# A change to a kernel

A Trainium2 kernel in raw Bass. Each change is traced through the code before it is run; then its result is given, and at the end why.

## The inputs

From the reference program:

~~~python
kernel_name = 'mk_early_fusion_d2_tok_img1024_r4_dbd7f9'
~~~

The reference program's inputs, by name, type and shape:

~~~text
x: float32 [16, 96, 96, 3]
txt: float32 [16, 77, 256]
L0_tok_W_proj: float32 [256, 768]
L0_tok_b_proj: float32 [256]
L0_tok_pos_emb: float32 [36, 256]
L0_attn_qkv_w: float32 [256, 768]
L0_attn_qkv_b: float32 [768]
L0_attn_out_w: float32 [256, 256]
L0_attn_out_b: float32 [256]
L0_ffn_up: float32 [8, 512, 256]
L0_ffn_gate: float32 [8, 512, 256]
L0_ffn_down: float32 [8, 256, 512]
L0_ffn_router: float32 [8, 256]
L0_ffn_w_up_s: float32 [512, 256]
L0_ffn_w_gate_s: float32 [512, 256]
L0_ffn_w_down_s: float32 [256, 512]
L1_attn_in_proj_w: float32 [512, 256]
L1_attn_in_proj_b: float32 [512]
L1_attn_conv_w: float32 [256, 1, 4]
L1_attn_conv_b: float32 [256]
L1_attn_x_proj_w: float32 [96, 256]
L1_attn_x_proj_b: float32 [96]
L1_attn_dt_proj_w: float32 [256, 64]
L1_attn_dt_proj_b: float32 [256]
L1_attn_A_log: float32 [1, 16]
L1_attn_D_param: float32 [256]
L1_attn_out_proj_w: float32 [256, 256]
L1_attn_out_proj_b: float32 [256]
L1_attn_skip_proj_w: float32 [256, 256]
L1_attn_skip_proj_b: float32 [256]
L1_ffn_clip_x: float32 [1]
L1_ffn_clip_down: float32 [1]
L1_ffn_w_gate: float32 [704, 256]
L1_ffn_w_up: float32 [704, 256]
L1_ffn_w_down: float32 [256, 704]
~~~

## The kernel

This version passes the check below. Parts that the changes do not touch are left out, as marked.

~~~python
from contextlib import ExitStack
import numpy as np
import concourse.bass as bass
from concourse import mybir
F32 = mybir.dt.float32
BF16 = mybir.dt.bfloat16
I32 = mybir.dt.int32
ALU = mybir.AluOpType
ACT = mybir.ActivationFunctionType
AX = mybir.AxisListType
P = 128
B, IMG, TXT, D = 16, 36, 77, 256
S = IMG + TXT
SROWS = S // 16 * 16
ATTN_LOADS = 9
T = B * S
KT = D // P
PATCH = 768
PK = PATCH // P
HEADS, HD = 16, 16
QUADS = HEADS // 4
HT8 = P // HD
EXPERTS, HID = 8, 512
HT = HID // P
EPS = 1e-5
LN_OPS, LN_VAR = 11, 7
CHOICE_OPS = 6
WORK = 9472
NEG = -1e30
UP, GATE, DOWN, EW = 0, KT * HID, 2 * KT * HID, 2 * KT * HID + HT * D
STATES, TAPS, RANK = 16, 4, 64
GB = 2
GROUPS = B // GB
N = GB * S
CHUNKS = STATES // 2
FFN, FT, FP = 704, 8, 88
# ... lines 37 to 47 stand in the diff
TAIL_SEQS = 4
EARLY_SEQS, LAST_SEQS = slice(0, B - GB), slice(B - GB, B)
FG = 4
ETILE = 128
ETILES = (T + EXPERTS * (ETILE - 1)) // ETILE
SLOTS = ETILES * ETILE
C_ID, C_MQ, C_MK, C_UP = 0, 128, 128 + S, 128 + 2 * S
C_REP = C_UP + S
C_E8 = C_REP + 32
C_K128 = C_E8 + EXPERTS
NK128 = (T + ETILE - 1) // ETILE
C_TILE = C_K128 + NK128
C_RES = C_TILE + ETILES
C_RES8 = C_RES + EXPERTS * B
NCONST = C_RES8 + EXPERTS
class Seq:
    def __init__(self, eng, sem, base=0):
        self.eng, self.sem, self.base, self.n = eng, sem, base, 0
    def done(self, instruction):
        instruction.then_inc(self.sem, 1)
        self.n += 1
    def wait(self):
        self.eng.wait_ge(self.sem, self.base + self.n)
    def step(self, instruction):
        self.done(instruction)
        self.wait()
def build(nc, a, out):
    ctx = ExitStack()
    with ctx:
        def sb(name, shape, dt=F32):
            return ctx.enter_context(nc.sbuf_tensor(name, shape, dt))
        def sem(name):
            return ctx.enter_context(nc.semaphore(name))
        ps = ctx.enter_context(nc.psum_tensor("ps", [P, 8, 512], F32))
        resid = sb("resid", [S, B, D])
        const = sb("const", [P, NCONST])
        identb = sb("identb", [P, P], BF16)
        mask_q = sb("mask_q", [S, S], BF16)
        mask_k = sb("mask_k", [S, S], BF16)
        ones2 = sb("ones2", [2, P])
        ones = ones2[0:1, :]
        onesf = sb("onesf", [P, P])
        round_at = sb("round_at", [P, 2])
        stats = sb("stats", [S, B, 6])
        lnt = sb("lnt", [S, 6, B])
        mean = sb("mean", [S, B])
        rstd = sb("rstd", [S, B])
        shift = sb("shift", [S, B])
        arena = sb("arena", [P, EXPERTS * EW])
        work = sb("work", [P, WORK])
        ident = const[:, C_ID:C_ID + P]
        def psb(bank):
            return ps[:, bank, :].bitcast(BF16)
        def decay_ps(n):
            return ps[:, 4 + n, 0:KT * N].rearrange("p (q s) -> p q s", s=S)
        def view(store, at, shape, parts=P):
            n = int(np.prod(shape))
            v = store[0:parts, at:at + n]
            if len(shape) > 1:
                names = "abcd"[:len(shape)]
                v = v.rearrange(f"p ({' '.join(names)}) -> p {' '.join(names)}", **{k: s for k, s in zip(names[1:], shape[1:])})
            return v
        class Place:
            def __init__(self, store, at=0):
                self.store, self.at = store, at
            def take(self, shape, parts=P):
                v = view(self.store, self.at, shape, parts)
                self.at += int(np.prod(shape))
                assert self.at <= self.store.shape[1], self.at
                return v
        pl = Place(arena)
        patches = pl.take((PK, B * IMG))
        tok_w = pl.take((PK, D))
        tok_bias = pl.take((KT,))
        pos = pl.take((KT, IMG))
        tokT = pl.take((KT, B * IMG))
        pl = Place(work)
        qk_w = pl.take((KT, 2 * KT, P))
        qk_b = pl.take((2 * KT,))
        v_w = pl.take((KT, D))
# ... lines 128 to 201 left out
        skip_w = pl.take((KT, D))
        outskip_b = pl.take((D,), 2)
# ... lines 204 to 209 left out
        xn3 = [pl.take((D,), S) for _ in range(GB)]
        x3T = [pl.take((KT, N)) for _ in range(2)]
        xpad = pl.take((KT, GB, TAPS - 1 + S))
# ... lines 213 to 283 left out
        xn3_ready, x3T_ps, x3T_ready, xin_ps, res_ps = sem("xn3_ready"), sem("x3T_ps"), sem("x3T_ready"), sem("xin_ps"), sem("res_ps")
# ... lines 285 to 308 left out
        def _(sp):
# ... lines 310 to 319 left out
            for dst, name in ((v_b, "v_b"), (o_b, "o_b")):
                sp.dma_start(dst[0:SROWS], a[name].broadcast_to([SROWS, D])).then_inc(attn_in, 16)
                sp.dma_start(dst[SROWS:S], a[name]).then_inc(attn_in, 16)
            for c, name in enumerate(("clip_x", "clip_h")):
                sp.dma_start(clips[:, c:c + 1], a[name].broadcast_to([P, 1])).then_inc(clip_in, 16)
# ... lines 325 to 327 left out
            sp.dma_start(slots_in.rearrange("(t p) d -> p t d", p=P),
                         zero.unsqueeze(1).broadcast_to([P, ETILES, D])).then_inc(slots_zeroed, 16)
# ... lines 330 to 345 left out
            for dst, name in ((in_w, "in_w"), (in_b, "in_b"), (conv_w, "conv_w"), (conv_b, "conv_b"), (rank_w, "rank_w"),
                              (rank_b, "rank_b"), (bc_w, "bc_w"), (bc_b, "bc_b"), (dt_w, "dt_w"), (dt_b, "dt_b"),
                              (d_par, "d_par"), (out_w, "out_w"), (skip_w, "skip_w"), (outskip_b, "outskip_b")):
                sp.dma_start(dst, a[name]).then_inc(ssm_in, 16)
            sp.dma_start(raw_d, a["f_down"]).then_inc(ffn_d_in, 16)
            sp.dma_start(a_neg, a["a_log"].broadcast_to([P, STATES])).then_inc(ssm_in, 16)
# ... lines 352 to 358 left out
            for g in range(GROUPS):
# ... lines 360 to 365 left out
                sp.dma_start(c_all[par], c_rows[par].unsqueeze(0).broadcast_to([P, STATES, N])).then_inc(c_in[par], 16)
# ... lines 367 to 371 left out
        def pool_attention(pool):
            def spread_keys(b):
                pool.wait_ge(qk_ready, b + 1)
                pool.tensor_tensor(kz, qkT[:, KT:2 * KT, :].unsqueeze(2).broadcast_to([P, KT, 2, S]),
                                   head_mask.unsqueeze(1).unsqueeze(3).broadcast_to([P, KT, 2, S]), ALU.mult).then_inc(kz_ready, 1)
            def spread_queries(b):
                pool.tensor_tensor(qz, qkT[:, 0:KT, :].unsqueeze(2).broadcast_to([P, KT, 2, S]),
                                   head_mask.unsqueeze(1).unsqueeze(3).broadcast_to([P, KT, 2, S]), ALU.mult).then_inc(qz_ready, 1)
# ... lines 380 to 401 left out
        def pool_ssm(pool):
# ... lines 403 to 410 left out
            def step(g, par, c_loads, more=True):
                for c in range(CHUNKS):
# ... lines 413 to 422 left out
                    pool.tensor_tensor(read[kp], state[kp], c_all[par][:, 2 * c:2 * c + 2, :].unsqueeze(2).broadcast_to([P, 2, KT, N]), ALU.mult)\
# ... lines 424 to 438 left out
        def _(pool):
# ... lines 440 to 443 left out
            pool.memset(ones2[:, :], 1.0).then_inc(pool_set, 1)
# ... lines 445 to 605 left out
        def act_ssm(act):
            def turn(g, par):
                act.wait_ge(x3T_ps, g + 1)
                act.activation(x3T[par], ps[:, 0, 0:KT * N].rearrange("p (k s) -> p k s", k=KT), ACT.Copy).then_inc(x3T_ready, 1)
            def normalise(g):
                for r in range(GB):
                    b = GB * g + r
                    act.activation(xn3[r], resid[:, b, :], ACT.Identity, bias=shift[:, bass.ds(b, 1)],
                                   scale=rstd[:, bass.ds(b, 1)]).then_inc(xn3_ready, 1)
            def pad(g):
                act.wait_ge(xin_ps, g + 1)
                for m in range(KT):
                    act.activation(xpad[:, m, :, TAPS - 1:], ps[:, 1, m * N:(m + 1) * N].rearrange("p (b s) -> p b s", b=GB),
# ... lines 619 to 648 left out
            def decays(g, c, par, first=False):
# ... lines 650 to 652 left out
                for n in range(2):
                    if not first:
                        act.wait_ge(state_ready, 2 * k + n + 1)
                    act.activation(decay_ps(n)[:, :, 1:], delta[par].rearrange("p k (b s) -> p (k b) s", b=GB)[:, :, 1:],
                                   ACT.Exp, scale=a_neg[:, 2 * c + n:2 * c + n + 1]).then_inc(decay_ready, 1)
            def step(g, par, more=True, before=True, turn_next=True):
                for c in range(CHUNKS):
# ... lines 660 to 665 left out
                    if more:
                        if c == AT_SILU:
                            silus(g + 1, 1 - par)
                        if c == AT_RANK_OUT:
                            projections(g + 1, 1 - par)
                        if c == AT_SOFTPLUS:
# ... lines 672 to 733 left out
        def dve_tokens(dve):
# ... lines 735 to 744 left out
            for m in range(KT):
                for c in range(2):
                    dve.wait_ge(tok_ps, 2 * m + c + 1)
                    h = B // 2 * IMG
                    dve.tensor_tensor(tokT[:, m, c * h:(c + 1) * h].rearrange("p (b n) -> p b n", n=IMG),
                                      ps[:, 2 * m + c, 0:h].rearrange("p (b n) -> p b n", n=IMG),
                                      pos[:, m, :].unsqueeze(1).broadcast_to([P, B // 2, IMG]), ALU.add).then_inc(tokT_ready, 1)
# ... lines 752 to 756 left out
        def dve_attention(dve):
# ... lines 758 to 761 left out
            def queries_keys(b):
                dve.wait_ge(qk_ps, b + 1)
                dve.tensor_tensor(qkT, ps[:, 1, 0:2 * KT * S].rearrange("p (t s) -> p t s", t=2 * KT),
                                  qk_b.unsqueeze(2).broadcast_to([P, 2 * KT, S]), ALU.add).then_inc(qk_ready, 1)
# ... lines 766 to 771 left out
            def maxima(b):
                for r in range(QUADS):
                    dve.wait_ge(score_ps, QUADS * b + r + 1)
                    dve.tensor_reduce(negmax[:, 0, 4 * r:4 * r + 4].unsqueeze(2), ps[0:S, 3 + r, 0:4 * S].rearrange("p (j s) -> p j s", j=4),
                                      AX.X, ALU.max, negate=True).then_inc(negmax_ready, 1)
                dve.wait_ge(negmax_ready, QUADS * b + QUADS)
                dve.tensor_copy(negmax[:, 1:3, 0:HEADS], negmax[:, 0, 0:HEADS].unsqueeze(1).broadcast_to([S, 2, HEADS])).then_inc(negmax3_ready, 1)
# ... lines 779 to 786 left out
            def weigh(b):
# ... lines 788 to 791 left out
                dve.tensor_tensor(attn_n.rearrange("p (h e) -> p h e", h=HEADS), heads[:, :, 0:HD],
                                  rsum.broadcast_to([S, HEADS, HD]), ALU.mult).then_inc(attn_ready, 1)
# ... lines 794 to 814 left out
            dve.tensor_copy(max_pick, const[0:96, C_REP:C_REP + HEADS].unsqueeze(2).broadcast_to([96, HEADS, P])).then_inc(pick_done, 1)
# ... lines 816 to 834 left out
        def dve_router(dve):
# ... lines 836 to 842 left out
            q.step(dve.tensor_tensor(rpick, logits, rtop.broadcast_to([S, B, EXPERTS]), ALU.is_equal))
            e8 = const[0:S, C_E8:C_E8 + EXPERTS].unsqueeze(1).broadcast_to([S, B, EXPERTS])
            q.step(dve.tensor_tensor(rpick, rpick, e8, ALU.mult))
            q.step(dve.tensor_reduce(rtop, rpick, AX.X, ALU.min))
            q.step(dve.tensor_tensor(chosen, rtop.broadcast_to([S, B, EXPERTS]), e8, ALU.is_equal))
            assert q.n == CHOICE_OPS
            dve.tensor_copy(chosenb[:, :, :], chosen).then_inc(chosen_ready, 1)
        def dve_slots(dve):
# ... lines 851 to 856 left out
            q.step(dve.tensor_tensor(etiles, summed[:, :, B - 1:B].broadcast_to([S, EXPERTS, NK128]),
                                     const[0:S, C_K128:C_K128 + NK128].unsqueeze(1).broadcast_to([S, EXPERTS, NK128]), ALU.is_gt))
# ... lines 859 to 862 left out
            q.step(dve.tensor_tensor(tile_ge, const[0:S, C_TILE:C_TILE + ETILES].unsqueeze(2).broadcast_to([S, ETILES, EXPERTS]),
                                     esum.unsqueeze(1).broadcast_to([S, ETILES, EXPERTS]), ALU.is_ge))
            q.step(dve.tensor_reduce(tile_e, tile_ge, AX.X, ALU.add))
            q.done(dve.tensor_scalar(tile_expert[:, :], tile_e[0:1, :], float(EXPERTS - 1), None, ALU.min))
            q.step(dve.scalar_tensor_tensor(out=summed, in0=ebase.unsqueeze(2).broadcast_to([S, EXPERTS, B]), scalar=float(ETILE),
# ... lines 868 to 1027 left out
        def dve_ssm_tables(dve):
# ... lines 1029 to 1035 left out
            dve.tensor_copy(pick, const[0:96, C_REP:C_REP + 32].unsqueeze(2).broadcast_to([96, 32, P])).then_inc(pick_done, 1)
        def dve_ssm(dve):
# ... lines 1038 to 1050 left out
            def normalise(g):
                for r in range(GB):
                    b = GB * g + r
# ... lines 1054 to 1061 left out
            def drives(g, c, par):
# ... lines 1063 to 1066 left out
                dve.tensor_tensor(drive[kp], dx[par].unsqueeze(1).broadcast_to([P, 2, KT, N]),
                                  ps[:, 2 + kp, 0:2 * N].rearrange("p (n s) -> p n s", n=2).unsqueeze(2).broadcast_to([P, 2, KT, N]),
# ... lines 1069 to 1081 left out
            def add_resid(g):
                dve.wait_ge(ssm_ps, g + 1)
                r = resid[:, bass.ds(GB * g, GB), :]
                dve.tensor_tensor(r, ps[0:S, 7, :].rearrange("p (b d) -> p b d", b=GB), r, ALU.add).then_inc(resid3_ready, 1)
                dve.wait_ge(resid3_ready, g + 1)
                for q in range(GB):
                    dve.bn_stats(stats[:, GB * g + q, :], resid[:, GB * g + q, :]).then_inc(stats_done, 1)
            def step(g, par, more=True, before=True, turn_next=True):
                for c in range(CHUNKS):
# ... lines 1091 to 1096 left out
                    if more and c == AT_STEPS:
# ... lines 1098 to 1159 left out
        def pe_attention(pe):
# ... lines 1161 to 1167 left out
            def queries_keys(b):
                pe.wait_ge(xT_ready, b + 1)
                for t in range(2 * KT):
                    for k in range(KT):
                        last = pe.matmul(ps[:, 1, t * S:(t + 1) * S], qk_w[:, k, t, :], xT[:, k, :],
                                         start=k == 0, stop=k == KT - 1, skip_group_check=True)
                last.then_inc(qk_ps, 1)
            def values(b):
                for k in range(KT):
                    last = pe.matmul(ps[0:S, 0, 0:D], xT[:, k, :], v_w[:, k, :], start=k == 0, stop=k == KT - 1, skip_group_check=True)
                last.then_inc(v_ps, 1)
            def scores(b):
                pe.wait_ge(kz_ready, b + 1)
                for t in range(KT):
                    for r in range(QUADS):
                        rows = slice(32 * r, 32 * r + 32)
                        pe.matmul(ps[0:S, 3 + r, 2 * t * S:2 * (t + 1) * S], qkT[rows, t, :], kz[rows, t, :, :],
                                  start=t == 0, stop=False, tile_position=(32 * r, 0), skip_group_check=True)
                for r in range(QUADS):
                    mask(r, mask_q, stop=True).then_inc(score_ps, 1)
            def scores_t(b):
                pe.wait_ge(qz_ready, b + 1)
                for half in range(2):
                    pe.wait_ge(negmax_ready, 4 * b + 2 * half + 2)
                    for t in range(KT):
                        for r in range(2 * half, 2 * half + 2):
                            rows = slice(32 * r, 32 * r + 32)
                            pe.matmul(ps[0:S, 3 + r, 2 * t * S:2 * (t + 1) * S], qkT[rows, KT + t, :], qz[rows, t, :, :],
                                      start=t == 0, stop=False, tile_position=(32 * r, 0), skip_group_check=True)
                for r in range(QUADS):
                    mask(r, mask_k, stop=False)
            def mask(r, m, stop):
                return pe.matmul(ps[0:S, 3 + r, 0:4 * S], identb[0:S, 0:S], m[:, :].unsqueeze(1).broadcast_to([S, 4, S]),
                                 start=False, stop=stop, skip_group_check=True)
# ... lines 1202 to 1204 left out
            def less_max(b):
                pe.wait_ge(nm_hi_ready, 2 * b + 2)
                pe.wait_ge(nm3_ready, 2 * b + 2)
                for r in range(QUADS):
                    for j in range(4):
                        last = pe.matmul(ps[0:S, 3 + r, j * S:(j + 1) * S], max_pick[:, 4 * r + j, 0:S], nm3, start=False, stop=True, skip_group_check=True)
                    last.then_inc(scoreT_ps, 1)
            def weighted(b):
                pe.wait_ge(v_ready, b + 1)
                for r in range(QUADS):
                    pe.wait_ge(probs_ready, QUADS * b + r + 1)
                    for j in range(4):
                        c = slice(32 * j, 32 * j + 32)
                        last = pe.matmul(ps[c, 7, r * S:(r + 1) * S], vh[:, 4 * r + j, :], probs[:, r, j, :],
                                         start=True, stop=True, tile_position=(0, 32 * j), skip_group_check=True)
# ... lines 1220 to 1276 left out
        def pe_score(pe, b):
            pe.wait_ge(xT2_ready, b + 1)
            for k in range(KT):
                last = pe.matmul(ps[0:S, 7, b * EXPERTS:(b + 1) * EXPERTS], xT2[:, k, b * S:(b + 1) * S], router_w[:, k, :],
                                 start=k == 0, stop=k == KT - 1, skip_group_check=True)
# ... lines 1282 to 1302 left out
        def pe_shared(pe):
            pe.wait_ge(xT2_ready, B)
            def group(g):
# ... lines 1306 to 1314 left out
                for pair in range(2):
                    pe.wait_ge(sresid_ready, 2 * g + pair + 1)
                    for r in range(2):
                        for m in range(HT):
                            b = 2 * pair + r
                            last = pe.matmul(ps[0:S, pair, r * D:(r + 1) * D], s_hT[:, m, b * S:(b + 1) * S],
                                             sh_w[:, DOWN + m * D:DOWN + (m + 1) * D], start=m == 0, stop=m == HT - 1,
                                             skip_group_check=True)
# ... lines 1323 to 1396 left out
        def pe_ffn(pe):
# ... lines 1398 to 1415 left out
                    pe.wait_ge((hid_even, fup_ready)[m % 2], g * (FT // 2) + m // 2 + 1)
                    for bank, w, done in ((2 * pair, gq, fgate_ps), (2 * pair + 1, uq, fup_ps)):
                        for k in range(KT):
                            last = pe.matmul(ps[0:FP, bank, 0:4 * S], w[:, k, m * FP:(m + 1) * FP], xqT[:, k, bass.ds(g * 4 * S, 4 * S)],
                                             start=k == 0, stop=k == KT - 1)
                        last.then_inc(done, 1)
            scales(1, FP)
            pe.wait_ge(dscale_ready, KT)
            for k in range(KT):
                last = pe.matmul(ps[:, 6, k * P:(k + 1) * P], onesf[:, :], diag_d[:, k, :], start=True, stop=True, skip_group_check=True)
            last.then_inc(dscaleT_ps, 1)
            for b in range(B):
                pe.wait_ge((hq_even, hq_odd)[b // 2 % 2], b // 4 + 1)
                if b >= 4:
                    pe.wait_ge(fy_ready, b - 3)
                for m in range(FT):
                    last = pe.matmul(ps[0:S, b % 4, 0:D], hq[:, m, b * S:(b + 1) * S], dq[:, m, :], start=m == 0, stop=m == FT - 1)
                last.then_inc(fdown_ps, 1)
        def pe_ssm(pe):
            def turn(g, first=False):
                pe.wait_ge(xn3_ready, GB * g + GB)
                if not first:
                    pe.wait_ge(proj_ready, 4 * g)
                for k in range(KT):
                    for r in range(GB):
                        last = pe.transpose(ps[:, 0, k * N + r * S:k * N + (r + 1) * S], xn3[r][:, k * P:(k + 1) * P], ident[0:S, 0:S])
                last.then_inc(x3T_ps, 1)
            def project_in(g, par, half, first=False):
                pe.wait_ge(x3T_ready, g + 1)
                if not first:
                    pe.wait_ge(softplus_ready, g)
                for m in range(half * KT, half * KT + KT):
                    for k in range(KT):
                        last = pe.matmul(ps[:, 1 - m // KT, m % KT * N:(m % KT + 1) * N], in_w[:, k, m * P:(m + 1) * P], x3T[par][:, k, :],
                                         start=k == 0, stop=k == KT - 1, skip_group_check=True)
                    if m % KT == KT - 1:
                        last.then_inc((xin_ps, res_ps)[m // KT], 1)
            def convolve(g):
                pe.wait_ge(xpad_ready, KT * g + KT)
                for m in range(KT):
                    for t in range(TAPS):
                        last = pe.matmul(ps[:, 1, m * N:(m + 1) * N], conv_diag[:, m, t, :], xpad[:, m, :, t:t + S],
                                         start=t == 0, stop=t == TAPS - 1, skip_group_check=True)
                last.then_inc(conv_ps, 1)
            def project_x(g, par):
                pe.wait_ge(xc_ready, KT * g + KT)
                pe.wait_ge(res_ready, KT * g + KT)
                for w, rows, at in ((rank_w, RANK, 0), (bc_w, 96, N)):
                    for k in range(KT):
                        last = pe.matmul(ps[0:rows, 0, at:at + N], w[:, k, :], xc[par][:, k, :], start=k == 0, stop=k == KT - 1,
                                         skip_group_check=True)
                last.then_inc(proj_ps, 1)
            def project_dt(g):
                pe.wait_ge(proj_ready, 4 * g + 1)
                for m in range(KT):
                    last = pe.matmul(ps[:, 1, m * N:(m + 1) * N], dt_w[:, m * P:(m + 1) * P], rankT, start=True, stop=True, skip_group_check=True)
                last.then_inc(dt_ps, 1)
            def spread(g, c, par):
                k, kp = g * CHUNKS + c, c % 2
                if c == 0:
                    pe.wait_ge(bc3_ready, 2 * g + 2)
                    pe.wait_ge(proj_ready, 4 * g + 4)
                pe.wait_ge(drive_ready, k + 1)
                for n in range(2):
                    last = pe.matmul(ps[:, 2 + kp, n * N:(n + 1) * N], pick[:, 2 * c + n, :], bc3[par], start=True, stop=True, skip_group_check=True)
                last.then_inc(b_ps, 1)
            def reduce(g, c, par):
                k, kp = g * CHUNKS + c, c % 2
                if c == 0:
                    pe.wait_ge(yT_ready, g + 1)
                    for m in range(KT):
                        pe.matmul(ps[:, 6, m * N:(m + 1) * N], d_diag[:, m, :], xc[par][:, m, :], start=m == 0, stop=False,
                                  skip_group_check=True)
                if c < CHUNKS - 1:
                    pe.wait_ge(pair_ready, (CHUNKS - 1) * g + c + 1)
                    pe.matmul(ps[:, 6, 0:KT * N], ident, read[kp][:, 0].rearrange("p k s -> p (k s)"), start=False,
                              stop=False, skip_group_check=True).then_inc(read_used, 1)
                else:
                    pe.wait_ge(read_ready, k + 3)
                    for n in range(2):
# ... lines 1496 to 1507 stand in the diff
                    for k in range(KT):
                        last = pe.matmul(ps[0:S, 7, r * D:(r + 1) * D], yT[:, k, r * S:(r + 1) * S], out_w[:, k, :], start=False,
                                         stop=k == KT - 1, skip_group_check=True)
                last.then_inc(ssm_ps, 1)
            def step(g, par, more=True, before=True, turn_next=True):
                for c in range(CHUNKS):
                    if c < CHUNKS - 1:
                        spread(g, c + 1, par)
                    elif more:
                        spread(g + 1, 0, 1 - par)
                    if not before and c <= OPENING:
                        project_in(1, 1, c)
                    if c == 0 and before:
                        reduce(g - 1, CHUNKS - 1, 1 - par)
                    if more:
                        if c == (AT_CONV if before else OPENING):
                            convolve(g + 1)
                        if c == AT_DT:
                            project_dt(g + 1)
                    if turn_next:
                        if c == AT_TURN:
                            turn(g + 2)
                        if c >= AT_IN:
                            project_in(g + 2, par, c - AT_IN)
                    if c > 0:
                        reduce(g, c - 1, par)
                    if before and c == AT_OUT:
# ... lines 1535 to 1544 stand in the diff
            turn(0, first=True)
            for half in range(2):
                project_in(0, 0, half, first=True)
            convolve(0)
            project_x(0, 0)
            project_dt(0)
            turn(1)
            spread(0, 0, 0)
            step(0, 0, before=False)
            with pe.Fori(0, (GROUPS - 4) // 2) as i:
                for half in range(2):
                    step(2 * i + 1 + half, 1 - half)
            step(GROUPS - 3, 1)
            step(GROUPS - 2, 0, turn_next=False)
            step(GROUPS - 1, 1, more=False, turn_next=False)
            reduce(GROUPS - 1, CHUNKS - 1, 1)
            project_out(GROUPS - 1)
        @block.tensor
        def _(pe):
            pe_tokens(pe)
            pe_attention(pe)
            pe_router(pe)
            pe_shared(pe)
            pe_experts(pe)
            pe_weights_down(pe)
            pe_ssm(pe)
            pe_ffn(pe)
def _constants():
    c = np.zeros((P, NCONST), np.float32)
    c[:, C_ID:C_ID + P] = np.eye(P)
    q, k = np.arange(S)[:, None], np.arange(S)[None, :]
    c[:S, C_MQ:C_MQ + S] = np.where(k > q, NEG, 0.0)
    c[:S, C_MK:C_MK + S] = np.where(k < q, NEG, 0.0)
    c[:S, C_UP:C_UP + S] = k > q
    c[:, C_REP:C_REP + 32] = np.tile(np.eye(32), (4, 1))
    c[:, C_E8:C_E8 + EXPERTS] = np.arange(EXPERTS) - EXPERTS
    c[:, C_K128:C_K128 + NK128] = ETILE * np.arange(NK128)
    c[:, C_TILE:C_TILE + ETILES] = np.arange(ETILES)
    c[:, C_RES:C_RES + EXPERTS * B] = np.arange(EXPERTS * B) % B > 0
    c[:, C_RES8:C_RES8 + EXPERTS] = 1.0
    return c
def _tiles(w, parts=P):
    return np.ascontiguousarray(w.reshape(-1, parts, w.shape[-1]).transpose(1, 0, 2))
def _layout(x, n):
    a = {}
    img = np.asarray(x["x"])
    a["patches"] = _tiles(np.ascontiguousarray(img.reshape(B, 6, 16, 6, 16, 3).transpose(2, 4, 5, 0, 1, 3)).reshape(PATCH, B * IMG))
    a["tok_w"] = _tiles(n["L0_tok_W_proj"].T)
    a["tok_b"] = n["L0_tok_b_proj"].reshape(KT, P).T
    a["pos"] = _tiles(n["L0_tok_pos_emb"].T)
    a["txt"] = n["txt"]
    qkv, qkv_b = n["L0_attn_qkv_w"], n["L0_attn_qkv_b"]
    a["qk_w"] = _tiles(qkv[:, :2 * D]).reshape(P, KT, 2 * KT, P)
    a["qk_b"] = qkv_b[:2 * D].reshape(2 * KT, P).T
    heads = np.array([8 * (j // 2) + 2 * r + j % 2 for r in range(QUADS) for j in range(4)])
    dims = (heads[:, None] * HD + np.arange(HD)[None, :]).reshape(-1)
    a["v_w"], a["v_b"] = _tiles(qkv[:, 2 * D:][:, dims]), qkv_b[None, 2 * D:][:, dims]
    a["o_w"], a["o_b"] = _tiles(n["L0_attn_out_w"][dims]), n["L0_attn_out_b"][None]
    a["head_mask"] = (np.arange(P)[:, None] // HD % 2 == np.arange(2)[None, :]).astype(np.float32)
    a["router_w"] = _tiles(n["L0_ffn_router"].T)
    def expert(gate, up, down):
        return np.concatenate([_tiles(w.T).reshape(P, -1) for w in (up, gate, down)], axis=1)
    a["sh_w"] = expert(n["L0_ffn_w_gate_s"], n["L0_ffn_w_up_s"], n["L0_ffn_w_down_s"])
    a["ex_w"] = np.stack([expert(n["L0_ffn_gate"][e], n["L0_ffn_up"][e], n["L0_ffn_down"][e]) for e in range(EXPERTS)])
    m = {k: n["L1_attn_" + k] for k in ("in_proj_w", "in_proj_b", "conv_w", "conv_b", "x_proj_w", "x_proj_b", "dt_proj_w",
                                        "dt_proj_b", "A_log", "D_param", "out_proj_w", "out_proj_b", "skip_proj_w", "skip_proj_b")}
    a["in_w"], a["in_b"] = _tiles(m["in_proj_w"].T), m["in_proj_b"].reshape(2 * KT, P).T
    a["conv_w"] = m["conv_w"].reshape(KT, P, TAPS).transpose(1, 0, 2)
    a["conv_b"] = m["conv_b"].reshape(KT, P).T
    a["rank_w"], a["rank_b"] = _tiles(m["x_proj_w"][:RANK].T), m["x_proj_b"][:RANK, None]
    a["bc_w"] = _tiles(np.tile(m["x_proj_w"][RANK:], (3, 1)).T)
    a["bc_b"] = np.tile(m["x_proj_b"][RANK:], 3)[:, None]
    a["dt_w"], a["dt_b"] = m["dt_proj_w"].T, m["dt_proj_b"].reshape(KT, P).T
    a["a_log"], a["d_par"] = m["A_log"], m["D_param"].reshape(KT, P).T
    a["out_w"], a["skip_w"] = _tiles(m["out_proj_w"].T), _tiles(m["skip_proj_w"].T)
    a["outskip_b"] = np.stack([m["out_proj_b"], m["skip_proj_b"]])
    a["f_gate"] = n["L1_ffn_w_gate"].reshape(FT, FP, D).transpose(1, 0, 2)
    a["f_up"] = n["L1_ffn_w_up"].reshape(FT, FP, D).transpose(1, 0, 2)
    a["f_down"] = _tiles(n["L1_ffn_w_down"])
    a["clip_x"], a["clip_h"] = n["L1_ffn_clip_x"][None], n["L1_ffn_clip_down"][None]
# ... lines 1625 to 1637 left out
~~~

## The check

Each version is built for the chip and then run in the instruction-level simulator with its race detector on. The run must end, and the outputs must be finite and agree with the reference within bounds. A version can fail by a data race, a semaphore race, a deadlock, NaN or inf, wrong values, a read of memory that it has not written, or a refusal by the build. The simulator fills memory that was never written with NaN and refuses most reads of bytes that still belong to an earlier tile.

## Change 1, to the kernel above

~~~diff
--- before.py
+++ after.py
@@ -37,11 +37,11 @@
 QMAX = 127.0
 ROUND = 1.5 * 2.0 ** 23
 S4 = S + S % 2
-AT_CONV, AT_SILU, AT_RANK, AT_RANK_OUT, AT_DT, AT_SOFTPLUS, AT_STEPS = 0, 1, 2, 3, 3, 4, 5
+AT_CONV, AT_SILU, AT_RANK, AT_RANK_OUT, AT_DT, AT_SOFTPLUS, AT_STEPS = 0, 1, 2, 3, 4, 4, 5
 AT_GATE, AT_OUT, AT_RESID = 1, 1, 2
 AT_NORMALISE, AT_TURN, AT_IN, AT_PAD = 4, 5, 6, 7
 OPENING = 1
-AT_SKIP = 4
+AT_SKIP = (3, 4)
 FIRST_SEQS, OTHER_SEQS = slice(0, 2 * GB), slice(2 * GB, B)
 BUT_ONE_SEQS, ONE_SEQ = slice(0, B - 1), slice(B - 1, B)
 ROUTER_BANKS = (0, 1, 3, 4)
@@ -1496,12 +1496,13 @@
                         last = pe.matmul(ps[:, 6, 0:KT * N], ident, read[kp][:, n].rearrange("p k s -> p (k s)"), start=False,
                                          stop=n == 1, skip_group_check=True)
                     last.then_inc(read_used, 1)
-            def skip(g, par):
-                for r in range(GB):
-                    for k in range(KT):
-                        pe.matmul(ps[0:S, 7, r * D:(r + 1) * D], x3T[par][:, k, r * S:(r + 1) * S], skip_w[:, k, :], start=r == 0 and k == 0,
-                                  stop=False, skip_group_check=True)
-                    pe.matmul(ps[0:S, 7, r * D:(r + 1) * D], ones2[:, 0:S], outskip_b, start=False, stop=False, skip_group_check=True)
+            def skip(g, par, r):
+                if r == 0:
+                    pe.matmul(ps[0:S, 7, 0:GB * D].rearrange("p (b d) -> p b d", b=GB), ones2[:, 0:S],
+                              outskip_b.unsqueeze(1).broadcast_to([2, GB, D]), start=True, stop=False, skip_group_check=True)
+                for k in range(KT):
+                    pe.matmul(ps[0:S, 7, r * D:(r + 1) * D], x3T[par][:, k, r * S:(r + 1) * S], skip_w[:, k, :], start=False,
+                              stop=False, skip_group_check=True)
             def project_out(g):
                 pe.wait_ge(yT_ready, g + 2)
                 for r in range(GB):
@@ -1535,10 +1536,10 @@
                         project_out(g - 1)
                     if more and c == AT_RANK:
                         project_x(g + 1, 1 - par)
-                    if c == AT_SKIP:
+                    if c in AT_SKIP:
                         if before:
                             pe.wait_ge(resid3_ready, g)
-                        skip(g, par)
+                        skip(g, par, AT_SKIP.index(c))
             pe.wait_ge(diag_done, KT * (TAPS + 1))
             pe.wait_ge(pick_done, 2)
             pe.wait_ge(wqT_ready, 2 + 2 * FT + 4)
~~~

### Trace

1. The hunks, in order.
   - Constants: `AT_DT` goes from 3 to 4, which moves `project_dt` (PSUM bank 1, `proj_ready`, `dt_ps`). `AT_SKIP` goes from 4 to `(3, 4)`.
   - `skip` gains an argument `r`. With r=0 it first issues one bias matmul over all 512 columns of bank 7 with `start=True`. Each call then issues KT=2 matmuls for its own r, all with `start=False`.
   - `step` calls `skip(g, par, AT_SKIP.index(c))` at c=3 and c=4, and waits `resid3_ready >= g` at both.

2. Bias matmul legality. S = 36+77 = 113, GB = 2, D = 256. The output `ps[0:S, 7, 0:GB * D]`, viewed as [113, 2, 256], is 512 fp32, exactly one 2 KiB bank. The stationary operand is `ones2[:, 0:S]`, [2, 113]. The moving operand is `outskip_b.unsqueeze(1).broadcast_to([2, GB, D])`, [2, 2, 256] with a zero step on the middle dim. Contraction is over 2 partitions on both sides, and both start at partition 0 (`ones2` is its own tensor, and `outskip_b` is taken with `parts=2`). The free size is 512 on each side. The Trainium skill's TensorE page limits the moving operand to 128×512 and the output to one bank; both limits are met exactly. A zero-step moving operand is also what `mask` feeds. Legal.

3. Does the accumulation survive the new order? Per group, the bank 7 issue order is:
   - c=3: bias (start), r=0 k=0, r=0 k=1
   - c=4: r=1 k=0, r=1 k=1
   - next step, c=1: `project_out`, r=0 k=0,1 then r=1 k=0,1, all `start=False`

   The Trainium skill's PSUM page says a first_mm matmul clears the bits over the whole bank on the quadrants it writes, overwrites its outputs and sets their bits. Partitions 0..112 touch all four quadrants, and all 512 columns are written. Both halves therefore hold the bias with bits set, and every later matmul adds. The r=1 half needs no start of its own. The sum per half is bias + x3T·skip_w + yT·out_w, the same terms as before with only the first one moved. The bias is added once per half through the broadcast. The values match, apart from fp32 rounding order.

4. Does anything else touch bank 7 between c=3 of step g and c=1 of step g+1? In the printed `pe_ssm`, `spread` uses banks 2 and 3, `reduce` bank 6, `turn` and `project_x` bank 0, `convolve` and `project_dt` bank 1, and `project_in` banks 1 and 0. ACT's `decay_ps` is in banks 4 and 5. `project_out(g - 1)` runs at c=1, two chunks before the new start. No intruder in the printed code.

5. Could the earlier start overwrite bank 7 while DVE still reads group g-1? `add_resid(g-1)` waits `ssm_ps >= g`, reads both halves in one `tensor_tensor`, and increments `resid3_ready` to g. PE waits for exactly g before the start at c=3, so the read has completed. Values: in step 1, the wait is for 1, given by `add_resid(0)`; in step 7, for 7, given by `add_resid(6)`. The second wait at c=4 is already met. The next increment, `add_resid(g)`, needs `ssm_ps >= g+1`, issued by PE only in the following step, so no later increment can stand in for the awaited one. Ordered.

6. Can the wait at c=3 block? `AT_RESID` = 2 and `project_out(g-1)` is issued at PE c=1. The DVE call site of `add_resid` is left out. If it is at chunk 2 as its name says, it needs `ssm_ps`, given at PE c=1, plus whatever precedes it in DVE's chunk 2. By the skip at c=3, PE has already issued `spread(g, 4)` and `reduce(g, 2)`, which come earlier in the same trip. Only `spread(g, 5)` and later would be held back, and chunk 2 work has no visible need of them. No cycle shows.

7. Step 0 has `before=False`, so no resid3 wait, and bank 7 is now started at c=3 instead of c=4. Earlier users of bank 7 in the printed code are the attention `weighted` and `pe_score`. Their consumers feed the residual and routing that precede these statistics. `turn(0)` waits `xn3_ready >= 2`, behind DVE's normalise of `resid`, and step 0 then passes `drive_ready` waits at each spread. The expert and weight code is left out, so its last use of the bank cannot be checked; but the start moves by only one chunk, behind four `spread` calls of step 0 and the earlier one. No printed line opens a hazard.

8. Operands of the moved `skip`. For r=0 it reads `x3T[par]` columns 0..112, for r=1 columns 113..225. They were written by ACT's `turn(g, par)` and waited for by `project_in(g, ...)` through `x3T_ready >= g+1`, earlier on PE: for g=0 in the prologue, for g=1 at c=0,1 of step 0, for g≥2 at c=6,7 of step g-2. The next overwrite is ACT's copy for g+2, which waits `x3T_ps >= g+3` from PE `turn(g + 2)` at c=5. Both skip calls precede that transpose in PE order, and the Trainium skill says matmuls complete in program order, so the increment comes after the reads. A second part at c=5 would have been issued after that turn; c=4 is still in time.
   `skip_w` and `outskip_b` arrive under `ssm_in` together with `in_w` and `conv_w`. The waits on `diag_done` and `pick_done` at the head of `pe_ssm` are unchanged, and no read moves ahead of them. `ones2` is set by Pool long before.

9. `project_dt(g+1)` at c=4. Its wait is `proj_ready >= 4(g+1)+1`, given by ACT's projections at c=3 (`AT_RANK_OUT`). It writes bank 1, whose convolution result must already have been read: `project_x(g+1)` at c=2 waited `xc_ready`, produced from that result. Going later cannot break that. The next writer of bank 1 is `project_in(g+2, half 0)` at c=6, which waits `softplus_ready >= g+2`, after softplus has read the dt result. PE c=4 < c=6, so order holds.

10. Is a deadlock opened by the delay? ACT's softplus(g+1) at c=4 waits `dt_ps >= g+2`. PE must now first pass, at c=3, `reduce(g, 2)` and skip r=0, and at c=4, `spread(g, 5)`.
   - `reduce(g, 2)` needs `pair_ready >= 7g+3`, built from chunk 2 and so from decays of chunk 2, which ACT issues before its chunk 4 softplus by any reading of its loop.
   - `spread(g, 5)` needs `drive_ready >= 8g+6`. It refills bank 2+1, last used by chunk 3, and the printed count cannot need drive 5 itself, since that drive reads this very matmul; a base offset lies in omitted lines. The drives needed depend on older states, not on softplus(g+1).
   - Skip r=0 needs only `add_resid(g-1)`, per step 6.

   DVE first needs the softplus result at `AT_STEPS` = 5. PE's `project_dt` sits before `reduce(g, 3)` in trip 4, so it does not wait for chunk 3's `pair_ready`. `AT_SOFTPLUS` = 4 is the same trip number as the new `AT_DT`, and no cycle forms. The last step has `more=False`, so no `project_dt` is issued there.

11. Call coverage. c runs 0..7; `AT_SKIP.index(3)` = 0 and `index(4)` = 1, Python integers even inside the `Fori`, since c is a static loop. Each group issues 1+4 matmuls, where it was 6 before. `skip` carries no increment, so no semaphore count changes.

12. Weighing. The riskiest new access is the full-bank start in bank 7 at c=3; `pe.wait_ge(resid3_ready, g)` closes it, and the bias matmul covering all 512 columns makes the later `start=False` halves sound. The remaining risk is a cycle through the left-out ACT and DVE chunk order, or an unseen bank 7 reader in step 0. The forecast is that the version passes.

Verdict before the run: it passes the check (chance of passing: 90 in 100).

### Result

The version passed the check. It also gave the right result on a Trainium2 chip.

## Why change 1 passed

A near version failed with a data race:

~~~text
RaceCondition: Single-core race (core 0)
WRITE(arena) without proper synchronization with prior op READ(arena) which is PE instruction #1919, but this WRITE is only synchronized with PE instructions through #1917.
Prior Instruction I-5213 :  PE Matmult out=[dt.float32@ps_set+3840:[[4096, 113], [1, 256]]] in=[dt.float32@sh_w_set+2148:[[3072, 128], [1, 256]], dt.float32@arena_set+625:[[24576, 128], [1, 113]]] start_tensor_calc=False stop_tensor_calc=False tile_size=(128, 128) tile_position=(0, 0) 
[cut]
~~~

From that version to this one:

~~~diff
--- before.py
+++ after.py
@@ -42,5 +42,5 @@
 AT_NORMALISE, AT_TURN, AT_IN, AT_PAD = 4, 5, 6, 7
 OPENING = 1
-AT_SKIP = (3, 5)
+AT_SKIP = (3, 4)
 FIRST_SEQS, OTHER_SEQS = slice(0, 2 * GB), slice(2 * GB, B)
 BUT_ONE_SEQS, ONE_SEQ = slice(0, B - 1), slice(B - 1, B)
~~~

The narrowest place is the second half of `skip`, which runs one trip after the first half, in trip 4 as before the change. It still reads `x3T[par][:, k, r * S:(r + 1) * S]`. ACT overwrites that buffer for group g+2 after `act.wait_ge(x3T_ps, g + 1)`, satisfied by the last transpose of `turn(g + 2)` at PE trip `AT_TURN` = 5. With `AT_SKIP = (3, 4)` both reads stand before that transpose on PE. The Trainium skill's TensorE page says matmuls complete in program order, so the increment covers them.

In the near version, `(3, 5)`, trip 5 issues the `turn` block, then `reduce(g, 4)`, then the second half of `skip`. The message fits: output offset 3840 = 7·512 + 256 is bank 7, half r=1, and the 113-wide operand at `arena_set+625` is an x3T slice. Read #1919 comes after #1917, the last PE instruction the WRITE is ordered behind; #1917 is likely the last transpose. The WRITE's own instruction is cut; likely it is the `ACT.Copy` into `x3T[par]`. The rule comes from the code: the semaphore covers only PE work issued up to its increment.

The bank 7 start also holds: `pe.wait_ge(resid3_ready, g)` precedes it in every step but step 0, which has no earlier group to wait for, and the bias matmul writes all 512 columns, so the later `start=False` matmuls add.

The trace in hindsight. Step 8 decided it, even naming the near fault: "A second part at c=5 would have been issued after that turn". Step 12 ranked the bank 7 start above this x3T read, which the near run shows to be the tighter one.

Step 5 is false in "issued by PE only in the following step": for g = 7 `project_out(GROUPS - 1)` runs after the last step. Step 3's "next step, c=1" has the same exception. Neither changes the order found.

Steps 6, 7, 9 and 10 rested partly on left-out ACT, DVE and expert lines; the pass settles their deadlock and bank 7 doubts for the simulator, and the chip run gave the right result.

To carry over. When part of a matmul group moves to a later trip of a pipelined loop, check that its operand reads still come, in PE issue order, before the instruction whose increment lets another engine overwrite that operand buffer.
